# A change to a kernel

A Trainium2 kernel in raw Bass. Each change is traced through the code before it is run; then its result is given, and at the end why.

## The inputs

From the reference program:

~~~python
kernel_name = 'mk_gnn_resnorm_d4_gnn_r32_3bca52'
~~~

The reference program's inputs, by name, type and shape:

~~~text
x: float32 [3125, 128]
src: int32 [100000]
dst: int32 [100000]
edge_attr_16: float32 [100000, 16]
edge_attr_32: float32 [100000, 32]
edge_type_9: int32 [100000]
L0_gnn_Wl1: float32 [128, 128]
L0_gnn_bl1: float32 [128]
L0_gnn_Wr1: float32 [128, 128]
L0_gnn_Wl2: float32 [128, 128]
L0_gnn_bl2: float32 [128]
L0_gnn_Wr2: float32 [128, 128]
L1_gnn_W_msg: float32 [128, 128]
L1_gnn_b_msg: float32 [128]
L1_gnn_edge_embed: float32 [9, 128]
L1_gnn_W_ih: float32 [384, 128]
L1_gnn_W_hh: float32 [384, 128]
L1_gnn_b_ih: float32 [384]
L1_gnn_b_hh: float32 [384]
L2_gnn_vn_emb: float32 [1, 128]
L2_gnn_conv_edge_w: float32 [3, 16, 128]
L2_gnn_conv_edge_b: float32 [3, 128]
L2_gnn_conv_w1: float32 [3, 128, 256]
L2_gnn_conv_b1: float32 [3, 256]
L2_gnn_conv_w2: float32 [3, 256, 128]
L2_gnn_conv_b2: float32 [3, 128]
L2_gnn_bn_gamma: float32 [3, 128]
L2_gnn_bn_beta: float32 [3, 128]
L2_gnn_vn_w1: float32 [2, 128, 256]
L2_gnn_vn_b1: float32 [2, 256]
L2_gnn_vn_g1: float32 [2, 256]
L2_gnn_vn_be1: float32 [2, 256]
L2_gnn_vn_w2: float32 [2, 256, 128]
L2_gnn_vn_b2: float32 [2, 128]
L2_gnn_vn_g2: float32 [2, 128]
L2_gnn_vn_be2: float32 [2, 128]
L3_gnn_Wl0: float32 [128, 128]
L3_gnn_bl0: float32 [128]
L3_gnn_Wr0: float32 [128, 128]
L3_gnn_br0: float32 [128]
L3_gnn_We0: float32 [32, 128]
L3_gnn_att0: float32 [4, 32]
L3_gnn_b0: float32 [128]
L3_gnn_g0: float32 [128]
L3_gnn_be0: float32 [128]
L3_gnn_Wl1: float32 [128, 128]
L3_gnn_bl1: float32 [128]
L3_gnn_Wr1: float32 [128, 128]
L3_gnn_br1: float32 [128]
L3_gnn_We1: float32 [32, 128]
L3_gnn_att1: float32 [4, 32]
L3_gnn_b1: float32 [128]
L3_gnn_g1: float32 [128]
L3_gnn_be1: float32 [128]
L3_gnn_Wl2: float32 [128, 128]
L3_gnn_bl2: float32 [128]
L3_gnn_Wr2: float32 [128, 128]
L3_gnn_br2: float32 [128]
L3_gnn_We2: float32 [32, 128]
L3_gnn_att2: float32 [1, 128]
L3_gnn_b2: float32 [128]
L3_gnn_g2: float32 [128]
L3_gnn_be2: float32 [128]
~~~

## The kernel

This version passes the check below. Parts that the changes do not touch are left out, as marked.

~~~python
import concourse.bass as bass
from concourse import mybir
from contextlib import ExitStack
F32, I32 = mybir.dt.float32, mybir.dt.int32
ALU, ACT, AX = mybir.AluOpType, mybir.ActivationFunctionType, mybir.AxisListType
P = 128
D = 128
N, E = 3125, 100000
TILES = -(-N // P)
NP = TILES * P
CH = 4
GE = CH * P
GROUPS = -(-E // GE)
CHUNKS = GROUPS * CH
EP = GROUPS * GE
STEPS = GROUPS + TILES - 1
RING = 8
# ... lines 18 to 24 stand in the diff
EPS = 1e-5
INV = (1.0 + EPS) ** -0.5
# ... lines 27 to 32 stand in the diff
            "L3_gnn_g0", "L3_gnn_be0", "L3_gnn_g1", "L3_gnn_be1"]
VEC_ROWS = (["L0_gnn_bl1", "L0_gnn_bl2", "L3_gnn_g2", "L3_gnn_be2"]
            + [f"L3_gnn_{v}{l}" for l in range(3) for v in ("bl", "br", "att", "b")])
def stages():
    whole = lambda *names: [(*n, False) for n in names]
    pieces = lambda *names: [(*n, True) for n in names]
    def norm(name):
# ... lines 40 to 51 stand in the diff
            yield from norm("sage")
        yield from pieces(("pe", f"sage {l} transpose"), ("act", f"sage {l} transposed"))
# ... lines 54 to 82 left out
ORDER = list(stages())
ENGINE = {name: engine for engine, name, _ in ORDER}
TURNS = {name: sum(not s[2] for s in ORDER[:k]) for k, (_, name, _) in enumerate(ORDER)}
PIECES = {name: sum(s[2] for s in ORDER[:k]) for k, (_, name, _) in enumerate(ORDER)}
def build(nc, a, out):
    ctx = ExitStack()
    with ctx:
        def sb(name, shape, dt=F32):
            return ctx.enter_context(nc.sbuf_tensor(name, shape, dt))
        def sem(name):
            return ctx.enter_context(nc.semaphore(name))
        res = sb("res", [P, NP])
        ht = sb("ht", [P, NP])
        agg = sb("agg", [P, NSP * 16])
        hr = sb("hr", [P, NP])
        w1 = sb("w1", [P, NP])
        w2 = sb("w2", [P, NP])
        xrb = sb("xrb", [P, TILES * 3 * D], BF16)
        right_parts = xrb[:, :].rearrange("p (t k f) -> p k t f", k=3, f=D)
        xr = xrb[:, :].bitcast(F32)
        cnt = xr[0:TYPES + 1, :]
        rdeg = sb("rdeg", [P, TILES])
# ... lines 105 to 110 left out
        ident = sb("ident", [P, P])
        identb = sb("identb", [P, P], BF16)
        iota_d = sb("iota_d", [P, P])
        iota_t = sb("iota_t", [P, TYPES])
        iota_s = sb("iota_s", [P, NSP])
        pcol = sb("pcol", [P, 3])
        ones = sb("ones", [P, P])
        selcnt = sb("selcnt", [TYPES + 1, 1])
        ends, endi, past_g = hr[:, 2000:2000 + GROUPS], hr[0:TILES - 1, 2200:2200 + GROUPS].bitcast(I32), \
# ... lines 120 to 125 stand in the diff
        idx_in = xr[:, 0:3 * CHUNKS].bitcast(I32).rearrange("p (k c) -> p k c", k=3)
        packed = w1[:, 0:GROUPS * 16]
        fields = agg
        fview = fields[:, :].rearrange("p (s f c) -> p s f c", f=4, c=CH)
# ... lines 130 to 136 stand in the diff
        need_i = sb("need_i", [1, NSP], I32)
        slot_i = sb("slot_i", [1, NSP], I32)
        RW = CHUNKS // CROWS * P
# ... lines 140 to 150 stand in the diff
        WT = [hr[:, RING * P + i * CH * 132:RING * P + (i + 1) * CH * 132] for i in range(2)]
        spare = [w[:, k * 512:(k + 1) * 512] for w in (w1, w2) for k in range(6)]
        rows = spare[0:RING]
# ... lines 154 to 176 left out
        W = {}
# ... lines 178 to 187 left out
        ps = ctx.enter_context(nc.psum_tensor("ps", [P, 4096], F32))
        def bank(i, n=512, p=P):
# ... lines 190 to 195 stand in the diff
        loaded = sem("loaded")
        lists_in = sem("lists_in")
        stored = sem("stored")
        dlink = sem("dlink")
        alink = sem("alink")
        plink = sem("plink")
        fcopy = sem("fcopy")
        n_loads, n_lists = len(loads) + 1, 6
        gathered = [sem(f"gathered{q}") for q in range(RING)]
# ... lines 205 to 210 stand in the diff
            d["gathered"], d["gathered before"] = gathered, list(before["gathered"])
            if name[:3] == "gat":
                used = [NSG // RING] * RING
            else:
                used = [-(-(GROUPS - q) // RING) for q in range(RING)]
                d["landed"], d["passes before"] = groups_landed, len(EDGES)
            before["gathered"] = [b + 16 * CH * k for b, k in zip(before["gathered"], used)]
            d["listed"], d["listed before"] = lists_made, before["listed"]
            before["listed"] += (GROUPS if "landed" in d else NSG) // 2 + 1
            if rows:
                d["edge_data"], d["rows"], d["rows before"] = edge_rows_in, rows, before["rows"]
                before["rows"] += 16 * rows * NSG // RING
# ... lines 223 to 236 stand in the diff
                eng.wait_ge(turn, TURNS[name])
            if PIECES[name]:
                for p in range(len(COLS)):
                    eng.wait_ge(piece[p], PIECES[name])
        def by_piece(eng, name):
            assert (name, True) in [s[1:] for s in ORDER]
            eng.wait_ge(turn, TURNS[name])
            for p, (c, w) in enumerate(COLS):
                if PIECES[name]:
# ... lines 246 to 252 stand in the diff
        def held(eng, semaphore, value):
            if not (isinstance(value, int) and value < 1):
                eng.wait_ge(semaphore, value)
        def on(s):
            return not isinstance(s, int) or s >= 0
        def walk(eng, body, ahead=0, rounds=1, each_turn=None):
            for s in range(-ahead, PEEL):
                body(s, s % RING)
            span = rounds * RING
            with eng.Fori(0, (STEPS - PEEL) // span) as j:
                if each_turn:
                    each_turn()
                for k in range(PEEL, PEEL + span):
                    body(j * span + k, k % RING)
# ... lines 267 to 272 stand in the diff
            sp.dma_start(endi[:, :], a["dst_ends"].to_broadcast([TILES - 1, GROUPS])).then_inc(lists_in, 16)
            for k, name in enumerate(("dst_cols", "next_cols", "type_cols")):
                sp.dma_start(idx_in[:, k, :], a[name]).then_inc(lists_in, 16)
            sp.dma_start(rows_i[:, :], a["dst_rows"].rearrange("(p k) e -> p (k e)", p=CROWS)).then_inc(lists_in, 16)
# ... lines 277 to 280 left out
            def store(made, x, dst):
                for p, (c, w) in enumerate(COLS):
                    sp.wait_ge(piece[p], PIECES[made] + 1)
                    t = c // P
                    sp.dma_start(dst[t * P:t * P + w].rearrange("(t p) f -> p t f", p=P),
                                 x[:, c:c + w].rearrange("p (t f) -> p t f", f=D)).then_inc(stored, 16)
# ... lines 287 to 298 left out
                        load(j * RING + u, u)
            sp.wait_ge(turn, TURNS["step order"] + 1)
# ... lines 301 to 308 stand in the diff
                    sp.dma_start(ea1[u % 4][0:64, :], a["ea16"][bass.ds(g * 64, 64), :]).then_inc(GIN[l]["edge_data"][u], 16)
                edge_rows(GIN[l], f"gin {l} edges", 4, gin_parts)
            for l in range(3):
                store(f"gat {l} left out", hr, table)
                H = HEADS[l]
# ... lines 314 to 328 left out
        def _(pool):
            n = 0
            def link(ins):
                nonlocal n
                n += 1
                ins.then_inc(plink, 1)
                pool.wait_ge(plink, n)
            for m in (ident, ones, selcnt):
                pool.memset(m[:, :], 0.0 if m is not ones else 1.0).then_inc(plink, 1)
                n += 1
            pool.memset(eps[:, :], EPS)
# ... lines 340 to 346 stand in the diff
            link(pool.affine_select(out=ident[:, :], in_=ident[:, :], compare_op=ALU.not_equal, fill=1.0, base=0,
                                    pattern=[[-1, P]], channel_multiplier=1))
            link(pool.affine_select(out=selcnt[:, :], in_=selcnt[:, :], compare_op=ALU.not_equal, fill=1.0, base=-TYPES,
                                    pattern=[[0, 1]], channel_multiplier=1))
            exact = dict(allow_small_or_imprecise_dtypes=True)
# ... lines 352 to 377 stand in the diff
                    held(pool, S["weighted"], 2 * k + 2 - RING)
                    pool.wait_ge(S["listed"], k + (1 + S["listed before"]))
# ... lines 380 to 382 left out
                def announce(k, slot, S=S):
                    for part in range(2):
                        q = (2 * slot + part) % RING
                        pool.wait_ge(S["gathered"][q], (k * 2 + (part - q)) * (16 * CH // RING)
                                     + (16 * CH + S["gathered before"][q]))
                    pool.sem_inc(S["landed"], 2)
# ... lines 389 to 395 stand in the diff
                    fetch_rows(slot, 0)
                    if not (isinstance(k, int) and k < 1):
                        announce(k - 1, (slot - 1) % RING)
                    fetch_rows(slot, 1)
                pairs, fetch = (NSG // 2, fetch_steps) if attention else (GROUPS // 2, fetch_groups)
# ... lines 401 to 411 stand in the diff
                        fetch(j * RING + k, k % RING)
                pool.wait_ge(S["listed"], pairs + 1 + S["listed before"])
# ... lines 414 to 416 left out
        def _(act):
            n = 0
            def stage(name):
                assert ENGINE[name] == "act"
                begin(act, name)
# ... lines 422 to 424 left out
            def root_of(name):
                for p, _, ts in pieces(name):
                    act.activation(root[:, ts.start:ts.stop], st[:, ts.start:ts.stop, 1], ACT.Sqrt,
                                   bias=eps[:, 0:1]).then_inc(piece[p], 1)
            def out_of_psum(name, dst, func=ACT.Copy, **more):
                for p, cs, _ in pieces(name):
                    if func == ACT.Copy:
                        act.copy(dst[:, cs], ps[:, cs]).then_inc(piece[p], 1)
                    else:
                        act.activation(dst[:, cs], ps[:, cs], func, **more).then_inc(piece[p], 1)
            def order_fields(s):
                g = act.value_load(group_i[0:1, bass.ds(s, 1)], min_val=0, max_val=GROUPS - 1)
                act.copy(fields[:, bass.ds(s * 16, 16)], packed[:, bass.ds(g * 16, 16)]).then_inc(fcopy, 1)
            act.wait_ge(turn, TURNS["step order"])
# ... lines 439 to 464 stand in the diff
                act.activation(w1[:, cs], w1[:, cs], ACT.Tanh, bias=W["col_L1_gnn_b_ih"][:, 2:3]).then_inc(piece[p], 1)
            out_of_psum("gru z gate", w2, ACT.Sigmoid, bias=gbias[:, 1:2])
            root_of("gru norm root")
            out_of_psum("gru transposed", ht, ACT.Identity, bias=vn[:, 0:1])
            for l in range(3):
# ... lines 470 to 477 left out
                if l < 2:
                    stage(f"gin {l} virtual up out")
                    for k in range(2):
                        v = act.activation(vm[:, k:k + 1], ps[:, 512 * k:512 * k + 1], ACT.Relu,
                                           scale=vs1[:, 2 * l + k:2 * l + k + 1], bias=vb1[:, 2 * l + k:2 * l + k + 1])
                    v.then_inc(turn, 1)
                    stage(f"gin {l} virtual down out")
                    act.activation(vt[:, :], ps[:, 0:1], ACT.Relu, scale=vs2[:, l:l + 1],
                                   bias=vb2[:, l:l + 1]).then_inc(turn, 1)
                for k in range(2):
                    out_of_psum(f"gin {l} up {k} out", w2 if k == 0 else hr, ACT.Relu,
                                bias=W["col_L2_gnn_conv_b1"][:, 2 * l + k:2 * l + k + 1])
                out_of_psum(f"gin {l} down out", w1, ACT.Relu if l < 2 else ACT.Identity,
                            scale=bnv[:, 2 * l:2 * l + 1], bias=bnv[:, 2 * l + 1:2 * l + 2])
            root_of("gin norm root")
            for l in range(3):
                H = HEADS[l]
                C = D // H
# ... lines 496 to 539 left out
        def _(pe):
            def stage(name):
                assert ENGINE[name] == "pe"
                begin(pe, name)
# ... lines 544 to 561 left out
            def scatter(s, u, S):
                if not (isinstance(s, int) and s < 2):
                    pe.wait_ge(S["added"], s - 1)
                for c in range(CH):
                    m = pe.matmul(bank(u % 2, P), rows[u][:, c * D:(c + 1) * D], OH[u][:, c * P:(c + 1) * P],
                                  start=(c == 0), stop=(c == CH - 1))
# ... lines 568 to 604 stand in the diff
            features_of("gru hn", (Whh[2], ht))
# ... lines 606 to 609 left out
            for l in range(3):
# ... lines 611 to 620 left out
                def body(s, u, S=S, project=project):
                    project(s + 1, (u + 1) % RING)
                    pe.wait_ge(S["onehot"], s + 1)
                    pe.wait_ge(S["rectified"], s + 1)
                    scatter(s, u, S).then_inc(S["scattered"], 1)
# ... lines 626 to 643 left out
            for l in range(3):
                H = HEADS[l]
                C = D // H
                KH = CH * H
# ... lines 648 to 708 left out
        def _(dve):
            n = 0
            def link(ins):
                nonlocal n
                n += 1
                ins.then_inc(dlink, 1)
                dve.wait_ge(dlink, n)
            def stage(name):
                assert ENGINE[name] == "dve"
                begin(dve, name)
# ... lines 719 to 739 left out
            targets = bank(7, P)
            def one_hot(s, u, S):
                dve.tensor_tensor(OH[u][:, :].rearrange("p (c d) -> p c d", d=P),
                                  dloc[:, bass.ds(s * CH, CH)][:, :, None].to_broadcast([P, CH, P]),
                                  targets[:, None, :].to_broadcast([P, CH, P]), ALU.is_equal).then_inc(S["onehot"], 1)
            def finish(S):
                if "landed" in S:
                    dve.wait_ge(S["landed"], GROUPS * (1 + S["passes before"]))
                for q in range(RING):
                    if "landed" not in S:
                        dve.wait_ge(S["gathered"][q], landed(NSG - RING + q, q, S, "gathered"))
                    if "rows" in S:
                        dve.wait_ge(S["edge_data"][q], landed(NSG - RING + q, q, S, "rows"))
                dve.wait_ge(S["added"], STEPS)
                dve.sem_inc(turn, 1)
            stage("step tables 1")
            dve.wait_ge(lists_in, 16 * n_lists)
            link(dve.tensor_copy(ends[0:TILES - 1, :], endi[:, :]))
# ... lines 758 to 769 stand in the diff
            link(dve.tensor_copy(tile_i[0:1, :], tstep[0:1, :]))
# ... lines 771 to 776 left out
            link(dve.tensor_scalar(taken_i[:, :], taken_g[:, :], 1.0, None, ALU.add))
# ... lines 778 to 784 stand in the diff
            link(dve.tensor_tensor(pk[:, 2], pk[:, 2], pk[:, 1], ALU.not_equal))
            link(dve.tensor_scalar(pk[:, 2], pk[:, 2], pcol[:, 2:3], None, ALU.max))
            dve.tensor_scalar(pk[:, 3], pk[:, 3], 0.0, float(TYPES - 1), ALU.max, ALU.min).then_inc(turn, 1)
            dve.wait_ge(turn, TURNS["step order"])
            def order_fields(s):
                g = dve.value_load(group_i[0:1, bass.ds(s, 1)], min_val=0, max_val=GROUPS - 1)
                dve.tensor_copy(fields[:, bass.ds(s * 16, 16)], packed[:, bass.ds(g * 16, 16)]).then_inc(fcopy, 1)
# ... lines 792 to 804 stand in the diff
            rv, pv = rows_f.rearrange("p (k e) -> p k e", e=P), pen.rearrange("p (k e) -> p k e", e=P)
# ... lines 806 to 818 left out
            for scale, bias, g, b, be in ((vs1, vb1, "vn_g1", "vn_b1", "vn_be1"), (vs2, vb2, "vn_g2", "vn_b2", "vn_be2")):
                link(dve.tensor_scalar(scale[:, :], V[g][:, :], INV, None, ALU.mult))
                link(dve.tensor_tensor(bias[:, :], V[b][:, :], scale[:, :], ALU.mult))
                link(dve.tensor_tensor(bias[:, :], bias[:, :], V[be][:, :], ALU.add))
# ... lines 823 to 860 stand in the diff
                        ins = dve.scalar_tensor_tensor(out=w1[:, cs], in0=ps[:, cs], scalar=rdeg[:, t:t + 1],
                                                       in1=W[f"L0_gnn_bl{l}"][:, :], op0=ALU.mult, op1=ALU.add)
                    ins.then_inc(piece[p], 1)
                for p, cs, _ in pieces(f"sage {l} add"):
                    dve.tensor_tensor(w1[:, cs], w1[:, cs], ps[:, cs], ALU.add).then_inc(piece[p], 1)
            for p, cs, ts in pieces("sage norm stats"):
# ... lines 867 to 874 stand in the diff
            for p, cs, _ in pieces("gru in add"):
                dve.tensor_tensor(w1[:, cs], w1[:, cs], ps[:, cs], ALU.add).then_inc(piece[p], 1)
            for p, cs, _ in pieces("gru state"):
                link(dve.tensor_tensor(hr[:, cs], ht[:, cs], w1[:, cs], ALU.subtract))
                link(dve.tensor_tensor(hr[:, cs], hr[:, cs], w2[:, cs], ALU.mult))
                dve.tensor_tensor(hr[:, cs], hr[:, cs], w1[:, cs], ALU.add).then_inc(piece[p], 1)
# ... lines 881 to 884 left out
            for l in range(3):
# ... lines 886 to 892 left out
                def add_term(s, u, S=S):
                    need = dve.value_load(need_i[0:1, bass.ds(s, 1)], min_val=1, max_val=GROUPS)
                    at = dve.value_load(slot_i[0:1, bass.ds(s, 1)], min_val=0, max_val=(RING - 1) * CH * D)
# ... lines 896 to 901 left out
                def body(s, u, S=S, add_term=add_term):
                    one_hot(s + 1, (u + 1) % RING, S)
                    add_term(s + 1, (u + 1) % RING)
                    add_sums(s, u, S)
# ... lines 906 to 924 left out
            for l in range(3):
                H = HEADS[l]
                C = D // H
                KH = CH * H
# ... lines 929 to 979 left out
                    dve.tensor_tensor(msg[u % 2], G[u][:, :], term[u % 2], ALU.add).then_inc(S["summed"], 1)
# ... lines 981 to 1028 left out
                def body(s, u):
                    for work, k in plan:
                        if on(s + k):
                            work(s + k, (u + k) % RING)
# ... lines 1033 to 1115 left out
~~~

## The check

Each version is built for the chip and then run in the instruction-level simulator with its race detector on. The run must end, and the outputs must be finite and agree with the reference within bounds. A version can fail by a data race, a semaphore race, a deadlock, NaN or inf, wrong values, a read of memory that it has not written, or a refusal by the build. The simulator fills memory that was never written with NaN and refuses most reads of bytes that still belong to an earlier tile.

## Change 1, to the kernel above

~~~diff
--- before.py
+++ after.py
@@ -18,7 +18,7 @@
 PEEL = 12
 NSG = STEPS + 4
 NSP = STEPS + 12
-BF16 = mybir.dt.bfloat16
+BF16, F16 = mybir.dt.bfloat16, mybir.dt.float16
 TYPES = 9
 CROWS = GROUPS // 2
 BIG = 1e30
@@ -27,6 +27,13 @@
 COLS = [(a, min(512, NP - a)) for a in range(0, NP, 512)]
 DVE_SHARE, ACT_SHARE = 72, 96
 AHEAD = 7
+HALF = NP // 2
+CB = 8
+GROUPS_B = CHUNKS // CB
+STEPS_B = GROUPS_B + TILES - 1
+COUNTED = NP + TYPES + 1
+BLOCKS = [range(4 * b, min(4 * b + 4, TILES)) for b in range(-(-TILES // 4))]
+BANKS = len(BLOCKS)
 assert (STEPS - PEEL) % (2 * RING) == 0 and NSG % (2 * RING) == 0 and CHUNKS % CROWS == 0
 VEC_COLS = ["L2_gnn_vn_emb", "L2_gnn_conv_b1", "L2_gnn_conv_b2", "L2_gnn_bn_gamma", "L2_gnn_bn_beta", "L2_gnn_vn_b1",
             "L2_gnn_vn_g1", "L2_gnn_vn_be1", "L2_gnn_vn_b2", "L2_gnn_vn_g2", "L2_gnn_vn_be2", "L1_gnn_b_ih", "L1_gnn_b_hh",
@@ -40,12 +47,11 @@
         return pieces(("dve", f"{name} norm stats"), ("act", f"{name} norm root"), ("dve", f"{name} norm out"))
     yield from whole(("pool", "constants"), ("dve", "step tables 1"), ("pe", "sum of tile ends"),
                      ("dve", "step tables 2"))
+    yield from whole(("dve", "step order"), ("dve", "adjacency"))
     yield from pieces(("pe", "transpose x"), ("act", "x transposed"))
-    yield from whole(("dve", "step order"))
+    yield from whole(("pe", "type counts"), ("act", "type counts out"))
     for l in (1, 2):
         yield from whole(("dve", f"sage {l} edges"))
-        if l == 1:
-            yield from whole(("pe", "degrees"), ("dve", "one over degree"))
         yield from pieces(("pe", f"sage {l} neighbours"), ("dve", f"sage {l} mean"), ("pe", f"sage {l} self"),
                           ("dve", f"sage {l} add"), ("act", f"sage {l} relu"))
         if l == 2:
@@ -120,6 +126,16 @@
             hr[:, 2400:2400 + GROUPS]
         past, gstep = hr[:, 2600:2600 + NSP], hr[:, 2900:2900 + NSP]
         gl = sb("gl", [P, 1])
+        past_b, tstep_b = hr[:, 1100:1100 + STEPS_B], hr[:, 1300:1300 + STEPS_B]
+        gl_b = sb("gl_b", [P, 1])
+        keep = sb("keep", [P, STEPS_B])
+        first_node = sb("first_node", [P, STEPS_B])
+        tile_b = sb("tile_b", [1, STEPS_B], I32)
+        group_b = sb("group_b", [1, STEPS_B], I32)
+        ends_b = sb("ends_b", [TILES - 1, 1], I32)
+        half_b = sb("half_b", [TILES - 1, 1], I32)
+        type_counts = sb("type_counts", [P, TILES * (TYPES + 1)])
+        node_ids = xr[:, NP:NP + HALF].bitcast(F16)
         tstep = sb("tstep", [P, NSP])
         tile_i = sb("tile_i", [1, NSP], I32)
         group_i = sb("group_i", [1, NSP], I32)
@@ -130,7 +146,6 @@
         src_i = sb("src_i", [P, NSP * CH], I32)
         dloc = sb("dloc", [P, NSP * CH])
         last = sb("last", [P, NSP * CH])
-        etype = hr[:, 1024:1024 + NSP * CH]
         src_g = sb("src_g", [P, CHUNKS + 2 * CH], I32)
         taken_g = sb("taken_g", [1, GROUPS])
         taken_i = sb("taken_i", [1, GROUPS], I32)
@@ -140,11 +155,20 @@
         rows_i = hr[0:CROWS, 0:RW].bitcast(I32)
         rows_f = w2[0:CROWS, 0:RW]
         pen = w2[0:CROWS, RW:2 * RW]
-        Gall = sb("gathered_rows", [P, RING * CH * D])
+        arena = sb("rows_and_onehots", [P, 2 * RING * CH * D])
+        Gall = arena[:, 0:RING * CH * D]
         G = [Gall[:, i * CH * D:(i + 1) * CH * D] for i in range(RING)]
-        OH = [sb(f"OH{i}", [P, CH * P]) for i in range(RING)]
+        OH = [arena[:, (RING + i) * CH * P:(RING + i + 1) * CH * P] for i in range(RING)]
         OHB = [sb(f"OHB{i}", [P, CH * P], BF16) for i in range(2)]
-        TOH = [sb(f"TOH{i}", [P, CH, TYPES + 1]) for i in range(2)]
+        TOHB = [sb(f"TOHB{i}", [P, CB, TYPES + 1], BF16) for i in range(2)]
+        local_dst = [sb(f"local_dst{i}", [P, CB]) for i in range(2)]
+        SOH = [x[:, i * HALF:(i + 1) * HALF].bitcast(BF16) for x in (w2, hr, ht, agg) for i in range(2)]
+        OHB8 = [xr[:, i * CB * P // 2:(i + 1) * CB * P // 2].bitcast(BF16) for i in range(2)]
+        far8 = xr[:, CB * P:2 * CB * P]
+        counts = [arena[:, i * COUNTED:(i + 1) * COUNTED] for i in range(2)]
+        by_target = [w1[:, :], w2[:, :]]
+        by_source = [arena[:, 0:NP], arena[:, NP:2 * NP], hr[:, :]]
+        ADJ = [w1[:, :], w2[:, :], arena[:, 0:NP], arena[:, NP:2 * NP]]
         ea1 = [sb(f"ea1{i}", [65, P]) for i in range(4)]
         pn = [sb(f"pn{i}", [16, P]) for i in range(RING)]
         ea4 = [hr[:, i * P:(i + 1) * P] for i in range(RING)]
@@ -190,6 +214,8 @@
             return ps[0:p, 512 * i:512 * i + n]
         turned = bank(0, CH * P // 2).bitcast(BF16)
         table = nc.dram_tensor("node_table", (NP, D), F32, kind="Internal").ap()
+        adjacency = nc.dram_tensor("adjacency", (TILES * P, NP), F32, kind="Internal").ap()
+        adjacency_t = nc.dram_tensor("adjacency_turned", (TILES * P, NP), F32, kind="Internal").ap()
         pen_rows = nc.dram_tensor("penalty_rows", (GROUPS * 16, P), F32, kind="Internal").ap()
         turn = sem("turn")
         piece = [sem(f"piece{p}") for p in range(len(COLS))]
@@ -205,6 +231,15 @@
         edge_rows_in = [sem(f"edge_rows{q}") for q in range(RING)]
         pairs_begun = sem("pairs_begun")
         lists_made, groups_landed = sem("lists_made"), sem("groups_landed")
+        source_onehot, source_used = sem("source_onehot"), sem("source_used")
+        local_targets, far_targets, target_onehot = sem("local_targets"), sem("far_targets"), sem("target_onehot")
+        bank_counted, bank_added, counts_out = sem("bank_counted"), sem("bank_added"), sem("counts_out")
+        blocks_turned, blocks_copied, turned_stored = sem("blocks_turned"), sem("blocks_copied"), sem("turned_stored")
+        counts_in = [sem(f"counts_in{i}") for i in range(len(ADJ))]
+        summed_up, sums_out = sem("summed_up"), sem("sums_out")
+        PARTS = BANKS + 1
+        FLUSH = 32
+        FIRST_IN = [16 * len(range(i, TILES, 2)) if i < 2 else 0 for i in range(len(ADJ))]
         before = dict(rows=0, listed=0, gathered=[0] * RING)
         def sems(name, *kinds, rows=0):
             d = {k: sem(f"{name}_{k}") for k in ("onehot", "scattered", "added", *kinds)}
@@ -223,14 +258,14 @@
             EDGES.append(name)
             return d
         EDGES = []
-        SUM = {p: sems(p, "rows_out") for p in ("sage 1 edges", "sage 2 edges", "gru edges")}
+        SUMS = ("sage 2 edges", "gru edges")
         GIN = [sems(f"gin {l} edges", "projected", "summed", "rectified", rows=1) for l in range(3)]
         GAT = [sems(f"gat {l} edges", "turned", "onehot_t", "projected", "summed", "leaky", "attended", "score",
                     "score_t", "scanned", "scan_back", "seg_rhs", "seg_max", "seg_out", "chunk_max", "step_max",
                     "new_max", "max_drop", "kept",
                     "far", "scale", "max_of_edge", "delta", "fall", "weight", "weighted", "rescaled", rows=2)
                for l in range(3)]
-        ALL = [*SUM.values(), *GIN, *GAT]
+        ALL = [*GIN, *GAT]
         HEADS = [4, 4, 1]
         def begin(eng, name):
             if TURNS[name]:
@@ -246,7 +281,7 @@
                     eng.wait_ge(piece[p], PIECES[name])
                 yield p, slice(c, c + w), range(c // P, (c + w) // P)
         STORES = 16 * 4
-        PASS_TABLES = ("sage 2 edges", "gru edges", *[f"gin {l} edges" for l in range(3)],
+        PASS_TABLES = (*[f"gin {l} edges" for l in range(3)],
                        *[f"gat {l} edges" for l in range(3)])
         IN_TABLE = {name: STORES + 16 * len(COLS) * (k + 1) for k, name in enumerate(PASS_TABLES)}
         block = ctx.enter_context(nc.Block())
@@ -267,6 +302,14 @@
         def landed(s, u, S, what):
             n, before = (CH, S["gathered before"][u]) if what == "gathered" else (S["rows"], S["rows before"])
             return (s - u) * (16 * n // RING) + (16 * n + before)
+        def by_twos(eng, body):
+            for s in range(2):
+                body(s, s)
+            with eng.Fori(1, STEPS_B // 2) as j:
+                for u in range(2):
+                    body(j * 2 + u, u)
+        def columns_of(b):
+            return slice(BLOCKS[b][0] * P, (BLOCKS[b][-1] + 1) * P)
         @block.sync
         def _(sp):
             sp.dma_start(src_g[:, 0:CHUNKS], a["src_cols"]).then_inc(lists_in, 16)
@@ -301,8 +344,34 @@
             pen_dst = pen_rows.rearrange("(p k h c) e -> h p k (c e)", k=2, h=4, c=CH)
             for h in range(4):
                 sp.dma_start(pen_dst[h], pen.rearrange("p (k x) -> p k x", k=2)).then_inc(stored, 16)
-            store("sage 1 relu", hr, table)
-            store("sage norm out", res, table)
+            begin(sp, "adjacency")
+            sp.sem_inc(counts_out, 1)
+            for t in range(TILES):
+                steps, at = STEPS_B, (STEPS_B - 1) % 2 * COUNTED
+                if t < TILES - 1:
+                    steps = sp.value_load(ends_b[t:t + 1, 0:1], min_val=1, max_val=STEPS_B)
+                    at = sp.value_load(half_b[t:t + 1, 0:1], min_val=0, max_val=COUNTED)
+                sp.wait_ge(bank_added, steps * PARTS)
+                sp.wait_ge(counts_out, FLUSH * t + 1)
+                sp.dma_start(adjacency[t * P:(t + 1) * P, :], arena[:, bass.ds(at, NP)]).then_inc(counts_out, 16)
+                sp.dma_start(type_counts[:, t * (TYPES + 1):(t + 1) * (TYPES + 1)],
+                             arena[:, bass.ds(at + NP, TYPES + 1)]).then_inc(counts_out, 16)
+            begin(sp, "sage 1 edges")
+            sp.wait_ge(counts_out, FLUSH * TILES + 1)
+            for t in range(TILES + 1):
+                if t < TILES:
+                    held(sp, blocks_turned, BANKS * (t - 1))
+                    sp.dma_start(by_target[t % 2], adjacency[t * P:(t + 1) * P, :]).then_inc(counts_in[t % 2], 16)
+                if t > 0:
+                    sp.wait_ge(blocks_copied, BANKS * t)
+                    sp.dma_start(adjacency_t[(t - 1) * P:t * P, :], by_source[(t - 1) % 3]).then_inc(turned_stored, 16)
+            sp.wait_ge(turned_stored, 16 * TILES)
+            for k, name in enumerate(SUMS):
+                begin(sp, name)
+                for t in range(TILES):
+                    i = k * TILES + t
+                    held(sp, summed_up, TILES + i - len(ADJ) + 1 if i >= len(ADJ) else 0)
+                    sp.dma_start(ADJ[i % len(ADJ)], adjacency_t[t * P:(t + 1) * P, :]).then_inc(counts_in[i % len(ADJ)], 16)
             for l in range(3):
                 store(f"gin {l} rows out", hr, table)
                 def gin_parts(g, u, l=l):
@@ -340,7 +409,7 @@
             pool.memset(src_g[:, CHUNKS:CHUNKS + 2 * CH], 0).then_inc(plink, 1)
             n += 1
             for i in range(2):
-                pool.memset(TOH[i][:, :, :], 1.0)
+                pool.memset(TOHB[i][:, :, :], 1.0)
             for i in range(4):
                 pool.memset(ea1[i][:, :], 1.0)
             pool.wait_ge(plink, n)
@@ -352,26 +421,27 @@
             pool.iota(iota_d[:, :], [[1, P]], base=0, channel_multiplier=0, **exact)
             pool.iota(iota_t[:, :], [[1, TYPES]], base=0, channel_multiplier=0, **exact)
             pool.iota(iota_s[:, :], [[1, NSP]], base=0, channel_multiplier=0, **exact)
+            pool.iota(node_ids, [[1, NP]], base=-HALF, channel_multiplier=0, **exact)
             pool.iota(pcol[:, 0:1], [[0, 1]], base=0, channel_multiplier=1, **exact)
             pool.iota(pcol[:, 1:2], [[0, 1]], base=P, channel_multiplier=P, **exact).then_inc(turn, 1)
             def order_fields(s):
                 g = pool.value_load(group_i[0:1, bass.ds(s, 1)], min_val=0, max_val=GROUPS - 1)
                 pool.tensor_copy(fields[:, bass.ds(s * 16, 16)], packed[:, bass.ds(g * 16, 16)]).then_inc(fcopy, 1)
+            pool.wait_ge(turn, TURNS["step order"])
+            with pool.Fori(0, (NSP - DVE_SHARE - ACT_SHARE) // 8) as j:
+                for i in range(8):
+                    order_fields(j * 8 + (DVE_SHARE + ACT_SHARE + i))
             for S, name in zip(ALL, EDGES):
-                src = a["x"] if name == "sage 1 edges" else table
                 attention = "rows before" in S and "turned" in S
                 index = src_i if attention else src_g
-                if name == "sage 1 edges":
-                    pool.wait_ge(lists_in, 16 * n_lists)
-                else:
-                    pool.wait_ge(stored, IN_TABLE[name])
+                pool.wait_ge(stored, IN_TABLE[name])
                 def list_rows(k, slot, S=S, index=index):
                     pool.tensor_copy(idx8[slot][:, :], index[:, bass.ds(k * 2 * CH, 2 * CH)]).then_inc(S["listed"], 1)
-                def fetch_rows(slot, part, S=S, src=src):
+                def fetch_rows(slot, part, S=S):
                     for i in range(part * CH, (part + 1) * CH):
                         q = (2 * slot + part) % RING
                         pool.indirect_dma_start(
-                            out=G[q][:, (i % CH) * D:(i % CH + 1) * D], out_offset=None, in_=src[:, :],
+                            out=G[q][:, (i % CH) * D:(i % CH + 1) * D], out_offset=None, in_=table[:, :],
                             in_offset=bass.IndirectOffsetOnAxis(ap=idx8[slot][:, i:i + 1], axis=0),
                         ).then_inc(S["gathered"][q], 16)
                 def fetch_steps(k, slot, S=S, list_rows=list_rows, fetch_rows=fetch_rows):
@@ -389,7 +459,7 @@
                 def fetch_groups(k, slot, S=S, list_rows=list_rows, fetch_rows=fetch_rows, announce=announce):
                     if not (isinstance(k, int) and k < RING // 2):
                         done = pool.value_load(taken_i[0:1, bass.ds(k * 2 + (1 - RING), 1)], min_val=1, max_val=STEPS)
-                        pool.wait_ge(S["summed"] if "summed" in S else S["rows_out"], done)
+                        pool.wait_ge(S["summed"], done)
                         pool.sem_inc(pairs_begun, 1)
                     pool.wait_ge(S["listed"], k + (1 + S["listed before"]))
                     list_rows(k + 1, (slot + 1) % RING)
@@ -401,11 +471,6 @@
                 peeled = RING + pairs % RING
                 list_rows(0, 0)
                 for k in range(peeled):
-                    if name == "sage 1 edges" and k == RING // 2:
-                        pool.wait_ge(turn, TURNS["step order"])
-                        with pool.Fori(0, (NSP - DVE_SHARE - ACT_SHARE) // 8) as j:
-                            for i in range(8):
-                                order_fields(j * 8 + (DVE_SHARE + ACT_SHARE + i))
                     fetch(k, k % RING)
                 with pool.Fori(0, (pairs - peeled) // RING) as j:
                     for k in range(peeled, peeled + RING):
@@ -439,26 +504,38 @@
             with act.Fori(0, ACT_SHARE // 8) as j:
                 for k in range(8):
                     order_fields(j * 8 + (DVE_SHARE + k))
-            def copy_rows(name):
-                S = SUM[name]
-                begin(act, name)
-                def body(s, u):
-                    need = act.value_load(need_i[0:1, bass.ds(s, 1)], min_val=1, max_val=GROUPS)
-                    at = act.value_load(slot_i[0:1, bass.ds(s, 1)], min_val=0, max_val=(RING - 1) * CH * D)
-                    held(act, S["scattered"], s - RING + 1)
-                    act.wait_ge(S["landed"], need + S["passes before"] * GROUPS)
-                    act.copy(rows[u], Gall[:, bass.ds(at, CH * D)]).then_inc(S["rows_out"], 1)
-                walk(act, body)
+            begin(act, "adjacency")
+            def target_onehots(s, u):
+                act.wait_ge(local_targets, s + 1)
+                held(act, target_onehot, s)
+                for c in range(CB):
+                    act.activation(far8[:, c * P:(c + 1) * P], iota_d[:, :], ACT.Abs, scale=-1.0,
+                                   bias=local_dst[u][:, c:c + 1]).then_inc(far_targets, 1)
+                act.wait_ge(far_targets, s * CB + CB)
+                held(act, bank_counted, s * PARTS - PARTS)
+                act.activation(OHB8[u], far8, ACT.Relu, scale=-1.0, bias=1.0).then_inc(target_onehot, 1)
+            by_twos(act, target_onehots)
             out_of_psum("x transposed", ht)
-            act.wait_ge(stored, STORES)
+            begin(act, "type counts out")
+            for c, w in COLS:
+                m = act.copy(cnt[:, c:c + w], ps[0:TYPES + 1, c:c + w])
+            m.then_inc(turn, 1)
+            begin(act, "sage 1 edges")
+            for t in range(TILES):
+                if t >= 3:
+                    act.wait_ge(turned_stored, 16 * (t - 2))
+                    act.wait_ge(summed_up, t - 2)
+                for b in range(BANKS):
+                    act.wait_ge(blocks_turned, BANKS * t + b + 1)
+                    act.copy(by_source[t % 3][:, columns_of(b)], ps[:, columns_of(b)]).then_inc(blocks_copied, 1)
             for l in (1, 2):
-                copy_rows(f"sage {l} edges")
+                if l == 1:
+                    act.wait_ge(turned_stored, 16 * TILES)
                 for p, cs, _ in pieces(f"sage {l} relu"):
                     act.activation(hr[:, cs], w1[:, cs], ACT.Relu).then_inc(piece[p], 1)
                 if l == 2:
                     root_of("sage norm root")
                 out_of_psum(f"sage {l} transposed", ht)
-            copy_rows("gru edges")
             out_of_psum("gru messages out", w2)
             out_of_psum("gru r gate", w1, ACT.Sigmoid, bias=gbias[:, 0:1])
             for p, cs, _ in pieces("gru n"):
@@ -568,37 +645,68 @@
                 return m
             stage("sum of tile ends")
             pe.matmul(bank(1, GROUPS, 1), ones[0:TILES - 1, 0:1], past_g[0:TILES - 1, :], start=True, stop=True)
+            pe.matmul(bank(2, STEPS_B), ones[0:TILES - 1, :], past_b[0:TILES - 1, :], start=True, stop=True)
             pe.matmul(bank(0, NSP), ones[0:TILES - 1, :], past[0:TILES - 1, :], start=True, stop=True).then_inc(turn, 1)
+            begin(pe, "adjacency")
+            def count_edges(s, u):
+                pe.wait_ge(target_onehot, s + 1)
+                for pair in range(0, CB, 2):
+                    pe.wait_ge(source_onehot, s * CB + (pair + 2))
+                    for b in range(PARTS):
+                        if pair == 0 and not (isinstance(s, int) and s < 1):
+                            pe.wait_ge(bank_added, s * PARTS + (b + 1 - PARTS))
+                        for c in (pair, pair + 1):
+                            to = ps[:, columns_of(b)] if b < BANKS else bank(BANKS, TYPES + 1)
+                            of = SOH[c][:, columns_of(b)] if b < BANKS else TOHB[u][:, c, :]
+                            m = pe.matmul(to, OHB8[u][:, c * P:(c + 1) * P], of, start=(c == 0), stop=(c == CB - 1))
+                        if pair == CB - 2:
+                            m.then_inc(bank_counted, 1)
+                    if pair < CB - 2:
+                        m.then_inc(source_used, 1)
+            by_twos(pe, count_edges)
             pe.wait_ge(loaded, 16 * n_loads)
             transpose_all("transpose x", res)
+            stage("type counts")
+            pe.wait_ge(counts_out, FLUSH * TILES + 1)
+            for t in range(TILES):
+                m = pe.transpose(ps[0:TYPES + 1, t * P:(t + 1) * P],
+                                 type_counts[:, t * (TYPES + 1):(t + 1) * (TYPES + 1)], ident[:, :])
+            m.then_inc(turn, 1)
+            begin(pe, "sage 1 edges")
+            def turn_tile(t):
+                pe.wait_ge(counts_in[t % 2], 16 * (t // 2 + 1))
+                for b in range(BANKS):
+                    if t:
+                        pe.wait_ge(blocks_copied, BANKS * (t - 1) + b + 1)
+                    for j in BLOCKS[b]:
+                        m = pe.transpose(ps[:, j * P:(j + 1) * P], by_target[t % 2][:, j * P:(j + 1) * P], ident[:, :])
+                    m.then_inc(blocks_turned, 1)
+            def sum_tile(to, x, adj):
+                for j in range(TILES):
+                    m = pe.matmul(to, x[:, j * P:(j + 1) * P], adj[:, j * P:(j + 1) * P],
+                                  start=(j == 0), stop=(j == TILES - 1))
+                m.then_inc(summed_up, 1)
+            turn_tile(0)
+            for t in range(TILES):
+                if t + 1 < TILES:
+                    turn_tile(t + 1)
+                pe.wait_ge(blocks_copied, BANKS * (t + 1))
+                held(pe, sums_out, t)
+                sum_tile(bank(BANKS, P), res, by_source[t % 3])
+            def sum_rows(name, x):
+                begin(pe, name)
+                for t in range(TILES):
+                    i = SUMS.index(name) * TILES + t
+                    pe.wait_ge(counts_in[i % len(ADJ)], 16 * (i // len(ADJ) + 1) + FIRST_IN[i % len(ADJ)])
+                    pe.wait_ge(sums_out, TILES + i - 3)
+                    sum_tile(bank(i % 4, P), x, ADJ[i % len(ADJ)])
             for l in (1, 2):
-                S = SUM[f"sage {l} edges"]
-                begin(pe, f"sage {l} edges")
-                def body(s, u, S=S, l=l):
-                    pe.wait_ge(S["rows_out"], s + 1)
-                    pe.wait_ge(S["onehot"], s + 1)
-                    m = scatter(s, u, S)
-                    if l == 1:
-                        for c in range(CH):
-                            m = pe.matmul(bank(2 + u % 2, P, TYPES + 1), TOH[u % 2][:, c, :],
-                                          OH[u][:, c * P:(c + 1) * P], start=(c == 0), stop=(c == CH - 1))
-                    m.then_inc(S["scattered"], 1)
-                walk(pe, body)
-                if l == 1:
-                    stage("degrees")
-                    for t in range(TILES):
-                        m = pe.matmul(ps[:, t:t + 1], cnt[:, t * P:(t + 1) * P], selcnt[:, :], start=True, stop=True)
-                    m.then_inc(turn, 1)
+                if l == 2:
+                    sum_rows("sage 2 edges", hr)
                 rows_of(f"sage {l} neighbours", agg, W[f"L0_gnn_Wl{l}"][:, :])
                 rows_of(f"sage {l} self", ht, W[f"L0_gnn_Wr{l}"][:, :])
                 transpose_all(f"sage {l} transpose", hr if l == 1 else res)
-            S = SUM["gru edges"]
-            begin(pe, "gru edges")
-            def body(s, u):
-                pe.wait_ge(S["rows_out"], s + 1)
-                pe.wait_ge(S["onehot"], s + 1)
-                scatter(s, u, S).then_inc(S["scattered"], 1)
-            walk(pe, body)
+            sum_rows("gru edges", res)
             Wih, Whh = ([W[f"L1_gnn_W_{v}h"][:, k * D:(k + 1) * D] for k in range(3)] for v in "ih")
             features_of("gru messages", (W["L1_gnn_W_msg"][:, :], agg), (W["L1_aug"][:, :], cnt))
             features_of("gru r", (Wih[0], w2), (Whh[0], ht))
@@ -758,12 +866,28 @@
             link(dve.tensor_scalar(pcol[:, 2:3], pcol[:, 0:1], float(P - 1), None, ALU.is_equal))
             link(dve.tensor_scalar(ends[0:TILES - 1, :], ends[0:TILES - 1, :], pcol[0:TILES - 1, 1:2], None, ALU.is_lt))
             link(dve.tensor_reduce(gl[0:TILES - 1, :], ends[0:TILES - 1, :], AX.X, ALU.add))
+            link(dve.tensor_reduce(gl_b[0:TILES - 1, :], ends[0:TILES - 1, :].rearrange("p (g h) -> p h g", h=2)[:, 1],
+                                   AX.X, ALU.add))
+            link(dve.tensor_tensor(gl_b[0:TILES - 1, :], gl_b[0:TILES - 1, :], pcol[0:TILES - 1, 0:1], ALU.add))
+            link(dve.tensor_scalar(past_b[0:TILES - 1, :], iota_s[0:TILES - 1, 0:STEPS_B], gl_b[0:TILES - 1, 0:1], None,
+                                   ALU.is_gt))
+            link(dve.tensor_copy(half_b[:, :], gl_b[0:TILES - 1, :]))
+            link(dve.tensor_scalar(half_b[:, :], half_b[:, :], 1, None, ALU.bitwise_and))
+            link(dve.tensor_scalar(half_b[:, :], half_b[:, :], float(COUNTED), None, ALU.mult))
+            link(dve.tensor_scalar(ends_b[:, :], gl_b[0:TILES - 1, :], 1.0, None, ALU.add))
             link(dve.tensor_scalar(past_g[0:TILES - 1, :], iota_s[0:TILES - 1, 0:GROUPS], gl[0:TILES - 1, 0:1], None,
                                    ALU.is_ge))
             link(dve.tensor_tensor(gl[0:TILES - 1, :], gl[0:TILES - 1, :], pcol[0:TILES - 1, 0:1], ALU.add))
             dve.tensor_scalar(past[0:TILES - 1, :], iota_s[0:TILES - 1, :], gl[0:TILES - 1, 0:1], None,
                               ALU.is_gt).then_inc(turn, 1)
             stage("step tables 2")
+            link(dve.tensor_copy(tstep_b, bank(2, STEPS_B)))
+            link(dve.memset(keep[:, 0:1], 0.0))
+            link(dve.tensor_tensor(keep[:, 1:STEPS_B], tstep_b[:, 1:STEPS_B], tstep_b[:, 0:STEPS_B - 1], ALU.is_equal))
+            link(dve.tensor_scalar(first_node[:, :], tstep_b, float(P), None, ALU.mult))
+            link(dve.tensor_copy(tile_b[0:1, :], tstep_b[0:1, :]))
+            link(dve.tensor_tensor(tstep_b[0:1, :], iota_s[0:1, 0:STEPS_B], tstep_b[0:1, :], ALU.subtract))
+            link(dve.tensor_copy(group_b[0:1, :], tstep_b[0:1, :]))
             link(dve.tensor_copy(tstep[:, :], bank(0, NSP)))
             link(dve.tensor_tensor(gstep[:, :], iota_s[:, :], tstep[:, :], ALU.subtract))
             link(dve.tensor_scalar(gstep[:, :], gstep[:, :], float(GROUPS - 1), None, ALU.min))
@@ -778,7 +902,7 @@
             pk = packed.rearrange("p (g f c) -> p f g c", f=4, c=CH)
             def chunks(x):
                 return x.rearrange("p (g c) -> p g c", c=CH)
-            dve.tensor_copy(pk[:, 0], chunks(src_g[:, 0:CHUNKS]))
+            dve.tensor_scalar(pk[:, 0], chunks(src_g[:, 0:CHUNKS]), float(HALF), None, ALU.subtract)
             dve.tensor_copy(pk[:, 1], chunks(idx_in[:, 0, :]))
             dve.tensor_copy(pk[:, 3], chunks(idx_in[:, 2, :]))
             link(dve.tensor_copy(pk[:, 2], chunks(idx_in[:, 1, :])))
@@ -792,13 +916,11 @@
             with dve.Fori(0, DVE_SHARE // 8) as j:
                 for k in range(8):
                     order_fields(j * 8 + k)
-            link(dve.memset(cnt[:, :], 0.0))
             dve.wait_ge(fcopy, NSP)
             def stepped(x):
                 return x[:, :].rearrange("p (s c) -> p s c", c=CH)
-            dve.tensor_copy(stepped(src_i), fview[:, :, 0])
+            dve.tensor_scalar(stepped(src_i), fview[:, :, 0], float(HALF), None, ALU.add)
             dve.tensor_copy(stepped(last), fview[:, :, 2])
-            dve.tensor_copy(stepped(etype), fview[:, :, 3])
             link(dve.tensor_scalar(tstep[:, :], tstep[:, :], float(P), None, ALU.mult))
             link(dve.tensor_tensor(stepped(dloc), fview[:, :, 1], tstep[:, :, None].to_broadcast([P, NSP, CH]),
                                    ALU.subtract))
@@ -823,38 +945,63 @@
             link(dve.tensor_tensor(gbias[:, :], V_gru[0][:, 0:2], V_gru[1][:, 0:2], ALU.add))
             dve.tensor_copy(identb[:, :], ident[:, :])
             dve.tensor_copy(vn[:, :], V["vn_emb"][:, :]).then_inc(turn, 1)
-            def sum_pass(S, first=False):
-                link(dve.memset(agg[:, 0:NP], 0.0))
-                link(dve.tensor_copy(targets, iota_d[:, :]))
-                def one_hot_all(s, u):
-                    if first:
-                        dve.tensor_tensor(TOH[u % 2][:, :, 0:TYPES],
-                                          etype[:, bass.ds(s * CH, CH)][:, :, None].to_broadcast([P, CH, TYPES]),
-                                          iota_t[:, None, :].to_broadcast([P, CH, TYPES]), ALU.is_equal)
-                    one_hot(s, u, S)
-                one_hot_all(0, 0)
-                def body(s, u):
-                    one_hot_all(s + 1, (u + 1) % RING)
-                    add_sums(s, u, S, first)
-                walk(dve, body)
-                finish(S)
-            def add_sums(s, u, S, first=False):
+            stage("adjacency")
+            dve.wait_ge(stored, STORES)
+            link(dve.memset(counts[1], 0.0))
+            def add_counts(s, u):
+                if not (isinstance(s, int) and s < 1):
+                    done = dve.value_load(tile_b[0:1, bass.ds(s - 1, 1)], min_val=0, max_val=TILES - 1)
+                    dve.wait_ge(counts_out, done * FLUSH + 1)
+                for b in range(PARTS):
+                    cs = columns_of(b) if b < BANKS else slice(NP, COUNTED)
+                    counted = ps[:, cs] if b < BANKS else bank(BANKS, TYPES + 1)
+                    dve.wait_ge(bank_counted, s * PARTS + (b + 1))
+                    dve.scalar_tensor_tensor(out=counts[u][:, cs], in0=counts[1 - u][:, cs], scalar=keep[:, bass.ds(s, 1)],
+                                             in1=counted, op0=ALU.mult, op1=ALU.add).then_inc(bank_added, 1)
+            def source_onehots(s, u):
+                g = dve.value_load(group_b[0:1, bass.ds(s, 1)], min_val=0, max_val=GROUPS_B - 1)
+                lists = packed[:, bass.ds(g * (4 * CB), 4 * CB)].rearrange("p (h f c) -> p h f c", h=2, f=4)
+                held(dve, target_onehot, s - 1)
+                dve.tensor_scalar(local_dst[u][:, :].rearrange("p (h c) -> p h c", h=2), lists[:, :, 1],
+                                  first_node[:, bass.ds(s, 1)], None, ALU.subtract).then_inc(local_targets, 1)
+                held(dve, bank_counted, s * PARTS - PARTS)
+                for h in range(2):
+                    dve.tensor_tensor(TOHB[u][:, h * CH:(h + 1) * CH, 0:TYPES],
+                                      lists[:, h, 3][:, :, None].to_broadcast([P, CH, TYPES]),
+                                      iota_t[:, None, :].to_broadcast([P, CH, TYPES]), ALU.is_equal)
+                for c in range(CB):
+                    if c == CB - 2 and not (isinstance(s, int) and s < 1):
+                        add_counts(s - 1, 1 - u)
+                    if c % 2 == 0 and c < CB - 2:
+                        held(dve, source_used, s * 3 + (c // 2 - 2))
+                    dve.tensor_scalar(SOH[c], node_ids, packed[:, bass.ds(g * (4 * CB) + (c // CH * 16 + c % CH), 1)], None,
+                                      ALU.is_equal).then_inc(source_onehot, 1)
+            by_twos(dve, source_onehots)
+            add_counts(STEPS_B - 1, (STEPS_B - 1) % 2)
+            dve.wait_ge(bank_added, STEPS_B * PARTS)
+            dve.sem_inc(turn, 1)
+            def sums_of(name):
+                stage(name)
+                first = 0 if name not in SUMS else TILES * (1 + SUMS.index(name))
+                for t in range(TILES):
+                    dve.wait_ge(summed_up, first + t + 1)
+                    summed = bank((first + t - TILES) % 4, P) if first else bank(BANKS, P)
+                    dve.tensor_copy(agg[:, t * P:(t + 1) * P], summed).then_inc(sums_out, 1)
+                dve.wait_ge(sums_out, first + TILES)
+                dve.sem_inc(turn, 1)
+            def add_sums(s, u, S):
                 t = dve.value_load(tile_i[0:1, bass.ds(s, 1)], min_val=0, max_val=TILES - 1)
                 if not (isinstance(s, int) and s < 1):
                     dve.wait_ge(S["added"], s)
                 dve.wait_ge(S["scattered"], s + 1)
                 w = agg[:, bass.ds(t * P, P)]
-                if first:
-                    cw = cnt[:, bass.ds(t * P, P)]
-                    dve.tensor_tensor(cw, cw, bank(2 + u % 2, P, TYPES + 1), ALU.add)
                 dve.tensor_tensor(w, w, bank(u % 2, P), ALU.add).then_inc(S["added"], 1)
+            dve.wait_ge(counts_out, FLUSH * TILES + 1)
+            link(dve.tensor_scalar(rdeg[:, :], type_counts[:, :].rearrange("p (t k) -> p t k", k=TYPES + 1)[:, :, TYPES], 1.0,
+                                   None, ALU.max))
+            link(dve.reciprocal(rdeg[:, :], rdeg[:, :]))
             for l in (1, 2):
-                stage(f"sage {l} edges")
-                sum_pass(SUM[f"sage {l} edges"], first=(l == 1))
-                if l == 1:
-                    stage("one over degree")
-                    link(dve.tensor_scalar(rdeg[:, :], ps[:, 0:TILES], 1.0, None, ALU.max))
-                    dve.reciprocal(rdeg[:, :], rdeg[:, :]).then_inc(turn, 1)
+                sums_of(f"sage {l} edges")
                 for p, _, ts in pieces(f"sage {l} mean"):
                     for t in ts:
                         cs = slice(t * D, (t + 1) * D)
@@ -867,8 +1014,7 @@
                 link(dve.tensor_tensor(w1[:, cs], hr[:, cs], res[:, cs], ALU.add))
                 row_stats(p, ts, w1)
             norm_out("sage norm out", res, w1)
-            stage("gru edges")
-            sum_pass(SUM["gru edges"])
+            sums_of("gru edges")
             for p, cs, _ in pieces("gru hn gated"):
                 dve.scalar_tensor_tensor(out=w1[:, cs], in0=ps[:, cs], scalar=V_gru[1][:, 2:3], in1=w1[:, cs],
                                          op0=ALU.add, op1=ALU.mult).then_inc(piece[p], 1)
~~~

### Trace

1. Hunks in order, with N=3125, TILES=25, NP=3200, GROUPS=196, NSP=232.
- Constants: HALF=1600, CB=8, GROUPS_B=98, STEPS_B=122, COUNTED=3210, BANKS=7.
- Stages: `step order` moves up; `adjacency`, `type counts` and `type counts out` are new; the degree stages go.
- Buffers: step tables in `hr`; `keep`, `first_node`, `type_counts`; `node_ids` in `xr`; `arena` joins Gall and OH; SOH, OHB8, `by_target`, `by_source` and ADJ alias existing tensors.
- DRAM `adjacency` and `adjacency_t`; about 17 new semaphores; PARTS=8, FLUSH=32. The SUM dicts go.
- SP: flush of counts, reload, store of the turned tiles, ADJ loads.
- Pool: fp16 iota, no sum gathers.
- ACT: one-hots, block copies.
- PE: counting, transposes, sums.
- DVE: tables, one-hots, count adds, `sums_of`.

2. Step tables. `past_b` (hr 1100..1221) and `tstep_b` (1300..1421) miss `rows_i` (0..1023) and `ends` (2000 up). `gl_b` plus p is the last step of tile p, so `ends_b` is its step count and `half_b` its parity times 3210. The sum goes to bank 2, apart from banks 0 and 1. `tile_b`, `keep` and `first_node` are taken from `tstep_b` before it is overwritten, each through `link`. The last group is 121-24=97, inside GROUPS_B.

3. Aliases. `node_ids` holds xr 3200..4799, the last 1600 of the 4800 words. OHB8 (0..1023) and `far8` (1024..2047) replace `idx_in`, whose last read precedes `adjacency`. Ids -1600..1599 are exact in fp16, and `src_i` adds HALF back. SOH covers w2 after `dve.wait_ge(stored, STORES)`, so the penalty DMA has finished. `packed` is w1, which SOH leaves alone. The two count halves end at 6420 of 8192 columns.

4. One-hot handshakes. For `local_dst[u]`, DVE waits for `target_onehot >= s-1`: step s-2's ACT reads are over. OHB8 and TOHB wait for `bank_counted >= 8s-8`, which is step s-2 counted. SOH at s=1 waits for `source_used` 1, 2, 3 at c=0, 2, 4; columns 6 and 7 follow `add_counts(s-1)`, which waited for every bank. At s=50 these are 148, 149, 150. Each matches the PE's last read of the column.

5. Does `add_counts` read the preceding half with no wait on its own engine? The wait `bank_counted >= 8s+b+1` implies that PE passed `bank_added >= 8(s-1)+b+1`, so that write is complete. Step 0 reads zeroed `counts[1]`; step 121 writes half 1, which is the constant SP uses for tile 24.

6. Flush. SP waits for `bank_added >= steps*8` and for `counts_out >= 32t+1` before tile t's two DMAs. All earlier increments are therefore in when the next pair starts; the +1 is the opening `sem_inc`. DVE at step s waits for the tiles before that of step s-1, so a half whose last step was s-2 has been flushed. The needed `bank_added` values are posted earlier, so there is no cycle.

7. Type counts. Each [128,10] slice transposes into `ps[0:10, t*P:...]`. PE waits for 801 on `counts_out`, so `type_counts` is complete. Column 9 stays 1.0 and yields the degree. `cnt` overwrites `xr` only after counting ends.

8. Transposed adjacency, data. `turn_tile` makes [source, target] blocks; `sum_tile` contracts over source against `res`, giving [feature, target] as `agg` needs. PE turns tile t+1 before summing tile t. `by_target[t%2]` is reloaded after `blocks_turned >= 7(t-1)`, so tile t-2 has been turned. Each `counts_in[i]` has one load outstanding, since the load two later waits for the PE turns that followed its wait.

9. Can `turned_stored` tell which store finished? Stores issue as
`sp.wait_ge(blocks_copied, BANKS * t)` then `.then_inc(turned_stored, 16)` for tile t-1. ACT reuses a `by_source` buffer after
`act.wait_ge(turned_stored, 16 * (t - 2))`.
At t=3 ACT needs tile 0's store and waits for 16. By then it has posted 21 block copies, so SP may have issued stores 0, 1 and 2, since store 2 needs only `blocks_copied >= 21`. No line of SP waits on `turned_stored` between them; its load waits concern `blocks_turned`.

10. The Trainium skill's DMA page says that a DMA posts its semaphore as up to 16 separate engine completions, that completion is not FIFO per issuing engine, and that two DMAs in flight on one semaphore let a count be met by the later one's early increments. So by the count alone 16 can be, say, 12 from store 0 and 4 from store 1. ACT would then overwrite `by_source[0]` while store 0 still reads it.

11. Does another wait rescue it? `act.wait_ge(summed_up, t - 2)` orders PE's reads of the buffer, not the DMA's. At t=10 the wait is 128 with, by the count alone, stores 7, 8 and 9 possibly outstanding; at t=24 it is 352 with stores 21 to 23. By the count alone, the ambiguity repeats at each wait. By the count alone, only the final `16 * TILES` wait is unambiguous.

12. Sums from DRAM. ADJ has a semaphore per slot, and FIRST_IN is 208 and 192 for the two slots already used. Load i waits for `summed_up >= 22+i`, freeing slot i-4. PE waits for `sums_out >= 22+i` before reusing bank i%4, and DVE reads the same bank number. `hr` holds the sage 1 rows; ACT rewrote it only after all turned stores landed.

13. Removed parts. Pool no longer waits on `lists_in`, but its first gather waits for the first GIN `stored` count, far downstream. The DVE set-up of `targets` in GIN and the loading of `res` pad rows stand on left-out lines. Removed Gall and OH equal the arena's 8192 words, and other growth is small.

14. The count pipeline closes, and no cycle shows. The one open place is the shared `turned_stored`: by the count alone, its increments from two or three concurrent DMAs can meet an intermediate wait. That wait comes before the reuse it should protect, so a semaphore race should be reported first, with the data race on `by_source` as its consequence. The remaining doubt is whether the detector treats stores from one queue as ordered.

Verdict before the run: it fails with a semaphore race (chance of passing: 27 in 100).

### Result

The version passed the check. It also gave the right result on a Trainium2 chip.

## Why change 1 passed

A near version failed with a data race:

~~~text
RaceCondition: Single-core race (core 0)
WRITE(hr) without proper synchronization with prior op READ(hr) that updates turned_stored to 384, but this WRITE only waited on turned_stored >= 368. The prior op is SDMA packets on HWDGE queue of SP (qSPDynamicHW) engines 0,1,2,3,4,5,6,7,8,9,10,11,12,13,14,15 (#164 on engine 0).
Prior Instruction I-1045 :  SP DMACopy wait:S[blocks_copied]>=168 out=[dt.float32@adjacency_turned_set+9420800:[[3200, 128], [1, 3200]]] in=[dt.float32@hr_set:[[3200, 128], [1, 3200]]] queue=qSPDynamicHW mode=Copy oob_is_err=True cce_op=AluOpType.bypass single_packet=False ant_dge_precooked=True  update:S[turned_stored]+=16
[cut]
~~~

From that version to this one:

~~~diff
--- before.py
+++ after.py
@@ -530,4 +530,6 @@
                     act.copy(by_source[t % 3][:, columns_of(b)], ps[:, columns_of(b)]).then_inc(blocks_copied, 1)
             for l in (1, 2):
+                if l == 1:
+                    act.wait_ge(turned_stored, 16 * TILES)
                 for p, cs, _ in pieces(f"sage {l} relu"):
                     act.activation(hr[:, cs], w1[:, cs], ACT.Relu).then_inc(piece[p], 1)
~~~

The easiest place to break was the third `by_source` buffer, which is `hr`. Store 23 reads it, and `act.activation(hr[:, cs], w1[:, cs], ACT.Relu)` then writes it. This version puts `act.wait_ge(turned_stored, 16 * TILES)` first. 400 is the total of all 25 stores, so no partial count can meet it.

The near version lacks only that wait. Its message names store 23: row offset 9420800 = 23·128·3200, `blocks_copied>=168` = 7·24, and an update to 384. Knowledge of 368 covers stores 0 to 22. ACT's own last wait is 352. The 368 likely comes through load 24, which SP issues after store 22.

Inside the loop, ACT's copy for tile t waits for `blocks_turned`. PE's turn waits for load t through `counts_in`. SP issued load t after store t-2, so also after store t-3, on the same queue; both should spread over 16 engines. What makes this reuse safe is a rule on the Trainium skill's DMA page: within one queue of one SDMA engine, when a later descriptor completes, earlier ones have finished reading. ACT needs only that read finished. SP issues no load between store 23 and that ReLU, so there the total is needed.

The trace in hindsight. Step 14 forecast a semaphore race from steps 9 to 11. Step 11 asked "Does another wait rescue it?" and looked only at `summed_up`. It passed over `act.wait_ge(blocks_turned, BANKS * t + b + 1)`, which leads to load t. At t=3, load 3 stands behind stores 0 and 1 on SP's queue, so store 0 has finished reading when ACT overwrites `by_source[0]`. The same holds at t=24 for store 21.

Step 10 judged 16 on `turned_stored` by the count alone, and it used the page's completion rule for a case that needs only read order. The checker gives store 23 the cumulative value 384 and reported no race on the intermediate waits. The reuse behind those waits is harmless here by read order.

Step 12 did note that `hr` is rewritten only after all turned stores landed, but gave it no weight.

To carry over. When a buffer read by a DMA store is reused under a count shared by several stores, check whether the writer also waits for a later DMA on the same queue and engines, since that proves the earlier read finished. For the last stores, where no later DMA follows, check for a wait on the full total.
